# Filling the constant one-rows of the key stacks by DMA instead of GpSimd memsets, with the start-up semaphore counts renumbered

A Trainium2 kernel in raw Bass, reviewed for correctness before it was run.

## The reference

~~~python
import numpy as np
import jax
import jax.numpy as jnp
def _softmax(x, axis=-1):
    return jax.nn.softmax(x, axis=axis)
def _gelu(x):
    return jax.nn.gelu(x, approximate=True)
def _silu(x):
    return jax.nn.silu(x)
def _sigmoid(x):
    return jax.nn.sigmoid(x)
def _layernorm(x, axis=-1, eps=1e-05):
    m = jnp.mean(x, axis=axis, keepdims=True)
    v = jnp.var(x, axis=axis, keepdims=True)
    return (x - m) / jnp.sqrt(v + eps)
def _scatter_add(tgt, idx, src, axis=0):
    return tgt.at[idx].add(src)
def _segment_sum(src, seg, n):
    return jax.ops.segment_sum(src, seg, n)
kernel_name = 'mk_seq_postln_d2_jaxref_r8_7e7147'
def setup_inputs(seed: int=0):
    np.random.seed(seed)
    _w = jnp.asarray
    def _L0_attn_setup():
        import jax, jax.numpy as jnp
        import numpy as np
        N_HEADS = 16
        key = jax.random.key(seed)
        k1, k2, k3 = jax.random.split(key, 3)
        B, T, C = (4, 256, 128)
        x = jax.random.normal(k1, (B, T, C), dtype=jnp.float32)
        w_qkv = jax.random.normal(k2, (C, 3 * C), dtype=jnp.float32) * (1.0 / np.sqrt(C))
        w_out = jax.random.normal(k3, (C, C), dtype=jnp.float32) * (1.0 / np.sqrt(C))
        return {'x': x, 'w_qkv': w_qkv, 'w_out': w_out}
    _L0_attn_in = _L0_attn_setup()
    def _L0_ffn_setup():
        import jax, jax.numpy as jnp
        import numpy as np
        D_IN, D_HID = (128, 512)
        def _ternary(key, shape):
            return jax.random.randint(key, shape, -1, 2).astype(jnp.float32)
        def _tlin(x, w, s):
            return jnp.einsum('bsi,oi->bso', x, w) * s
        key = jax.random.key(seed)
        ks = jax.random.split(key, 12)
        inv = lambda fan: 1.0 / np.sqrt(fan).astype(np.float32)
        return {'x': jax.random.normal(ks[0], (4, 256, D_IN), dtype=jnp.float32), 'w1_w': _ternary(ks[1], (D_HID, D_IN)), 'w1_s': jax.random.uniform(ks[2], (D_HID,), dtype=jnp.float32) * inv(D_IN), 'w2_w': _ternary(ks[3], (D_HID, D_IN)), 'w2_s': jax.random.uniform(ks[4], (D_HID,), dtype=jnp.float32) * inv(D_IN), 'h1_w': _ternary(ks[5], (D_HID, D_HID)), 'h1_s': jax.random.uniform(ks[6], (D_HID,), dtype=jnp.float32) * inv(D_HID), 'h2_w': _ternary(ks[7], (D_HID, D_HID)), 'h2_s': jax.random.uniform(ks[8], (D_HID,), dtype=jnp.float32) * inv(D_HID), 'w3_w': _ternary(ks[9], (D_IN, D_HID)), 'w3_s': jax.random.uniform(ks[10], (D_IN,), dtype=jnp.float32) * inv(D_HID)}
    _L0_ffn_in = _L0_ffn_setup()
    def _L1_attn_setup():
        import jax, jax.numpy as jnp
        import numpy as np
        B, S, DIM = (2, 1024, 128)
        NH, NKV, HD = (16, 4, 64)
        GROUPS = NH // NKV
        CHUNK = 128
        THETA = 10000.0
        def _slopes(h):
            return jnp.asarray([2.0 ** (-8.0 / h * (i + 1)) for i in range(h)], dtype=jnp.float32)
        def _rope_tables(s, d):
            inv = 1.0 / THETA ** (np.arange(0, d, 2, dtype=np.float64) / d)
            freqs = np.outer(np.arange(s, dtype=np.float64), inv)
            emb = np.concatenate([freqs, freqs], axis=-1)
            return (jnp.asarray(np.cos(emb), jnp.float32), jnp.asarray(np.sin(emb), jnp.float32))
        def _apply_rope(x, cos, sin):
            x1, x2 = jnp.split(x, 2, axis=-1)
            rot = jnp.concatenate([-x2, x1], axis=-1)
            return x * cos + rot * sin
        def _lightning_attn(q, k, v, slopes, chunk):
            b, h, s, d = q.shape
            nc = s // chunk
            t = jnp.arange(chunk, dtype=jnp.float32)
            sl = slopes[:, None, None]
            mask = jnp.where(t[:, None] >= t[None, :], jnp.exp(-sl * (t[:, None] - t[None, :])), 0.0)
            q_dec = jnp.exp(-slopes[:, None] * (t + 1.0))[..., None]
            k_dec = jnp.exp(-slopes[:, None] * (chunk - 1.0 - t))[..., None]
            blk_dec = jnp.exp(-slopes * chunk)[None, :, None, None]
            def to_chunks(x):
                return x.reshape(b, h, nc, chunk, d).transpose(2, 0, 1, 3, 4)
            qc, kc, vc = (to_chunks(q), to_chunks(k), to_chunks(v))
            def step(kv, inp):
                qi, ki, vi = inp
                scores = jnp.einsum('bhtd,bhsd->bhts', qi, ki) * mask
                o = jnp.einsum('bhts,bhsd->bhtd', scores, vi) + jnp.einsum('bhtd,bhde->bhte', qi * q_dec, kv)
                kv = blk_dec * kv + jnp.einsum('bhtd,bhte->bhde', ki * k_dec, vi)
                return (kv, o)
            kv0 = jnp.zeros((b, h, d, d), q.dtype)
            _, outs = jax.lax.scan(step, kv0, (qc, kc, vc))
            return outs.transpose(1, 2, 0, 3, 4).reshape(b, h, s, d)
        key = jax.random.key(seed)
        k0, k1, k2, k3, k4 = jax.random.split(key, 5)
        x = jax.random.normal(k0, (B, S, DIM), jnp.float32)
        Wq = jax.random.normal(k1, (NH * HD, DIM), jnp.float32) * 0.02
        Wk = jax.random.normal(k2, (NKV * HD, DIM), jnp.float32) * 0.02
        Wv = jax.random.normal(k3, (NKV * HD, DIM), jnp.float32) * 0.02
        Wo = jax.random.normal(k4, (DIM, NH * HD), jnp.float32) * 0.02
        return {'x': x, 'Wq': Wq, 'Wk': Wk, 'Wv': Wv, 'Wo': Wo}
    _L1_attn_in = _L1_attn_setup()
    def _L1_ffn_setup():
        import jax, jax.numpy as jnp
        import numpy as np
        B, P, D, D_MLP, E, K = (2, 256, 128, 512, 8, 2)
        key = jax.random.key(seed)
        k_x, k_g, k_in, k_out = jax.random.split(key, 4)
        s_in = 1.0 / np.sqrt(D).astype(np.float32)
        s_out = 1.0 / np.sqrt(D_MLP).astype(np.float32)
        return {'x': jax.random.normal(k_x, (B, P, D), dtype=jnp.float32), 'W_gate': jax.random.normal(k_g, (D, E), dtype=jnp.float32) * s_in, 'W_in': jax.random.normal(k_in, (E, D, D_MLP), dtype=jnp.float32) * s_in, 'b_in': jnp.zeros((E, D_MLP), dtype=jnp.float32), 'W_out': jax.random.normal(k_out, (E, D_MLP, D), dtype=jnp.float32) * s_out, 'b_out': jnp.zeros((E, D), dtype=jnp.float32)}
    _L1_ffn_in = _L1_ffn_setup()
    _d = {'L0_attn_x': _L0_attn_in['x'], 'L0_attn_w_qkv': _L0_attn_in['w_qkv'], 'L0_attn_w_out': _L0_attn_in['w_out'], 'L0_ffn_w1_w': _L0_ffn_in['w1_w'], 'L0_ffn_w1_s': _L0_ffn_in['w1_s'], 'L0_ffn_w2_w': _L0_ffn_in['w2_w'], 'L0_ffn_w2_s': _L0_ffn_in['w2_s'], 'L0_ffn_h1_w': _L0_ffn_in['h1_w'], 'L0_ffn_h1_s': _L0_ffn_in['h1_s'], 'L0_ffn_h2_w': _L0_ffn_in['h2_w'], 'L0_ffn_h2_s': _L0_ffn_in['h2_s'], 'L0_ffn_w3_w': _L0_ffn_in['w3_w'], 'L0_ffn_w3_s': _L0_ffn_in['w3_s'], 'L1_attn_Wq': _L1_attn_in['Wq'], 'L1_attn_Wk': _L1_attn_in['Wk'], 'L1_attn_Wv': _L1_attn_in['Wv'], 'L1_attn_Wo': _L1_attn_in['Wo'], 'L1_ffn_W_gate': _L1_ffn_in['W_gate'], 'L1_ffn_W_in': _L1_ffn_in['W_in'], 'L1_ffn_b_in': _L1_ffn_in['b_in'], 'L1_ffn_W_out': _L1_ffn_in['W_out'], 'L1_ffn_b_out': _L1_ffn_in['b_out']}
    _x0 = _d['L0_attn_x']
    _d['L0_attn_x'] = jax.random.normal(jax.random.fold_in(jax.random.key(seed), 1), (4, 1024, 128), dtype=_x0.dtype)
    del _x0
    return _d
def reference(L0_attn_x, L0_attn_w_qkv, L0_attn_w_out, L0_ffn_w1_w, L0_ffn_w1_s, L0_ffn_w2_w, L0_ffn_w2_s, L0_ffn_h1_w, L0_ffn_h1_s, L0_ffn_h2_w, L0_ffn_h2_s, L0_ffn_w3_w, L0_ffn_w3_s, L1_attn_Wq, L1_attn_Wk, L1_attn_Wv, L1_attn_Wo, L1_ffn_W_gate, L1_ffn_W_in, L1_ffn_b_in, L1_ffn_W_out, L1_ffn_b_out):
    def _L0_attn_ref(x, w_qkv, w_out):
        import jax, jax.numpy as jnp
        import numpy as np
        N_HEADS = 16
        B, T, C = x.shape
        H = N_HEADS
        D = C // H
        qkv = x @ w_qkv
        q, k, v = jnp.split(qkv, 3, axis=-1)
        q = q.reshape(B, T, H, D).transpose(0, 2, 1, 3)
        k = k.reshape(B, T, H, D).transpose(0, 2, 1, 3)
        v = v.reshape(B, T, H, D).transpose(0, 2, 1, 3)
        scale = 1.0 / np.sqrt(D)
        scores = jnp.einsum('bhqd,bhkd->bhqk', q, k) * scale
        causal = jnp.tril(jnp.ones((T, T), dtype=bool))
        scores = jnp.where(causal[None, None, :, :], scores, -jnp.inf)
        weights = jax.nn.softmax(scores, axis=-1)
        out = jnp.einsum('bhqk,bhkd->bhqd', weights, v)
        out = out.transpose(0, 2, 1, 3).reshape(B, T, C)
        return out @ w_out
    def _L0_ffn_ref(x, w1_w, w1_s, w2_w, w2_s, h1_w, h1_s, h2_w, h2_s, w3_w, w3_s):
        import jax, jax.numpy as jnp
        import numpy as np
        D_IN, D_HID = (128, 512)
        def _ternary(key, shape):
            return jax.random.randint(key, shape, -1, 2).astype(jnp.float32)
        def _tlin(x, w, s):
            return jnp.einsum('bsi,oi->bso', x, w) * s
        h = jax.nn.silu(_tlin(x, w1_w, w1_s)) * _tlin(x, w2_w, w2_s)
        h = jax.nn.gelu(_tlin(h, h1_w, h1_s), approximate=False)
        h = jax.nn.gelu(_tlin(h, h2_w, h2_s), approximate=False)
        return _tlin(h, w3_w, w3_s)
    def _L1_attn_ref(x, Wq, Wk, Wv, Wo):
        import jax, jax.numpy as jnp
        import numpy as np
        B, S, DIM = (2, 1024, 128)
        NH, NKV, HD = (16, 4, 64)
        GROUPS = NH // NKV
        CHUNK = 128
        THETA = 10000.0
        def _slopes(h):
            return jnp.asarray([2.0 ** (-8.0 / h * (i + 1)) for i in range(h)], dtype=jnp.float32)
        def _rope_tables(s, d):
            inv = 1.0 / THETA ** (np.arange(0, d, 2, dtype=np.float64) / d)
            freqs = np.outer(np.arange(s, dtype=np.float64), inv)
            emb = np.concatenate([freqs, freqs], axis=-1)
            return (jnp.asarray(np.cos(emb), jnp.float32), jnp.asarray(np.sin(emb), jnp.float32))
        def _apply_rope(x, cos, sin):
            x1, x2 = jnp.split(x, 2, axis=-1)
            rot = jnp.concatenate([-x2, x1], axis=-1)
            return x * cos + rot * sin
        def _lightning_attn(q, k, v, slopes, chunk):
            b, h, s, d = q.shape
            nc = s // chunk
            t = jnp.arange(chunk, dtype=jnp.float32)
            sl = slopes[:, None, None]
            mask = jnp.where(t[:, None] >= t[None, :], jnp.exp(-sl * (t[:, None] - t[None, :])), 0.0)
            q_dec = jnp.exp(-slopes[:, None] * (t + 1.0))[..., None]
            k_dec = jnp.exp(-slopes[:, None] * (chunk - 1.0 - t))[..., None]
            blk_dec = jnp.exp(-slopes * chunk)[None, :, None, None]
            def to_chunks(x):
                return x.reshape(b, h, nc, chunk, d).transpose(2, 0, 1, 3, 4)
            qc, kc, vc = (to_chunks(q), to_chunks(k), to_chunks(v))
            def step(kv, inp):
                qi, ki, vi = inp
                scores = jnp.einsum('bhtd,bhsd->bhts', qi, ki) * mask
                o = jnp.einsum('bhts,bhsd->bhtd', scores, vi) + jnp.einsum('bhtd,bhde->bhte', qi * q_dec, kv)
                kv = blk_dec * kv + jnp.einsum('bhtd,bhte->bhde', ki * k_dec, vi)
                return (kv, o)
            kv0 = jnp.zeros((b, h, d, d), q.dtype)
            _, outs = jax.lax.scan(step, kv0, (qc, kc, vc))
            return outs.transpose(1, 2, 0, 3, 4).reshape(b, h, s, d)
        b, s, _ = x.shape
        q = (x @ Wq.T).reshape(b, s, NH, HD).transpose(0, 2, 1, 3)
        k = (x @ Wk.T).reshape(b, s, NKV, HD).transpose(0, 2, 1, 3)
        v = (x @ Wv.T).reshape(b, s, NKV, HD).transpose(0, 2, 1, 3)
        cos, sin = _rope_tables(s, HD)
        q = _apply_rope(q, cos, sin)
        k = _apply_rope(k, cos, sin)
        k = jnp.repeat(k, GROUPS, axis=1)
        v = jnp.repeat(v, GROUPS, axis=1)
        out = _lightning_attn(q, k, v, _slopes(NH), CHUNK)
        out = out.transpose(0, 2, 1, 3).reshape(b, s, NH * HD)
        return out @ Wo.T
    def _L1_ffn_ref(x, W_gate, W_in, b_in, W_out, b_out):
        import jax, jax.numpy as jnp
        import numpy as np
        B, P, D, D_MLP, E, K = (2, 256, 128, 512, 8, 2)
        gate_logits = jnp.einsum('bpd,de->bpe', x, W_gate)
        top_w, top_idx = jax.lax.top_k(gate_logits, K)
        top_w = jax.nn.softmax(top_w, axis=-1)
        combine = jnp.einsum('bpke,bpk->bpe', jax.nn.one_hot(top_idx, E, dtype=x.dtype), top_w)
        out = jnp.zeros_like(x)
        for e in range(E):
            h = jax.nn.gelu(jnp.einsum('bpd,dm->bpm', x, W_in[e]) + b_in[e], approximate=False)
            y = jnp.einsum('bpm,md->bpd', h, W_out[e]) + b_out[e]
            out = out + combine[..., e, None] * y
        return out
    x = L0_attn_x
    x = _layernorm(x + _L0_attn_ref(x, L0_attn_w_qkv, L0_attn_w_out), axis=-1)
    x = _layernorm(x + _L0_ffn_ref(x, L0_ffn_w1_w, L0_ffn_w1_s, L0_ffn_w2_w, L0_ffn_w2_s, L0_ffn_h1_w, L0_ffn_h1_s, L0_ffn_h2_w, L0_ffn_h2_s, L0_ffn_w3_w, L0_ffn_w3_s), axis=-1)
    x = _layernorm(x + _L1_attn_ref(x, L1_attn_Wq, L1_attn_Wk, L1_attn_Wv, L1_attn_Wo), axis=-1)
    x = _layernorm(x + _L1_ffn_ref(x, L1_ffn_W_gate, L1_ffn_W_in, L1_ffn_b_in, L1_ffn_W_out, L1_ffn_b_out), axis=-1)
    return x
_drawn_inputs = setup_inputs
def setup_inputs(seed=0):
    import zlib
    import numpy as np
    out = dict(_drawn_inputs(seed))
    spreads = {'L1_ffn_b_in': (0.0, 0.1), 'L1_ffn_b_out': (0.0, 0.1)}
    factors = {'L0_ffn_w1_w': 3.378,
     'L0_ffn_w1_s': 5.553,
     'L0_ffn_w2_w': 3.269,
     'L0_ffn_w2_s': 5.12,
     'L0_ffn_h1_w': 3.311,
     'L0_ffn_h1_s': 6.304,
     'L0_ffn_h2_w': 3.126,
     'L0_ffn_h2_s': 4.635,
     'L0_ffn_w3_w': 3.45,
     'L0_ffn_w3_s': 5.805}
    for name, (base, spread) in spreads.items():
        noise = np.random.default_rng([zlib.crc32(name.encode()), seed]).standard_normal(out[name].shape)
        drawn = base * np.exp(spread * noise) if base else spread * noise
        out[name] = jnp.asarray(drawn.astype(out[name].dtype))
    for name, factor in factors.items():
        out[name] = (out[name] * factor).astype(out[name].dtype)
    return out
~~~

## The kernel before

This version passed the check below.

Parts that the change does not touch are left out, as marked.

~~~python
import math
from contextlib import ExitStack
import numpy as np
import concourse.bass as bass
from concourse import mybir
F32 = mybir.dt.float32
BF16 = mybir.dt.bfloat16
U32 = mybir.dt.uint32
ALU = mybir.AluOpType
ACT = mybir.ActivationFunctionType
AX = mybir.AxisListType
P = 128
B, T, C = 4, 1024, 128
NT = B * T
EPS = 1e-5
H0, D0 = 16, 8
HQ = 4
NU = B * (H0 // HQ)
KT = T // P
QC = T // 512
PARTS = 3
SROWS = PARTS * PARTS * D0
MROW = 96
SCALE0 = float(D0) ** -0.5
NEG = -1.0e30
NBANK = 3
NSLOT = 12
def exp_plan():
    groups = []
    for qc in range(QC):
        q0 = 512 * qc
        for kt in range(4 * qc + 1):
            groups.append((qc, [[(h, kt, q0, 512, 0)] for h in range(HQ)]))
        a = 4 * qc
        groups.append((qc, [[(h, a + 1, q0 + 128, 384, 0), (h, a + 3, q0 + 384, 128, 384)] for h in range(HQ)]))
        groups.append((qc, [[(h, a + 2, q0 + 256, 256, 256 * (h % 2)) for h in (g, g + 1)] for g in (0, 2)]))
    return groups
# ... lines 38 to 45 left out
GROUPS = exp_plan()
NG = len(GROUPS)
STEPS = [s for _, g in GROUPS for s in g]
NS = len(STEPS)
DIAGONAL = [g for g, (_, st) in enumerate(GROUPS) if any(x[2] == x[1] * P for y in st for x in y)]
GROUP_OF = [g for g, (_, steps) in enumerate(GROUPS) for _ in steps]
HALF_GROUP = 1 + max(g for g, (_, st) in enumerate(GROUPS) if any(min(x[1] * P, x[2]) < 512 for y in st for x in y))
FIRST_STEP = [GROUP_OF.index(g) for g in range(NG)]
ITEMS = max_plan()
NI = len(ITEMS) + 1
KEYS_ITEM = min(k for k, (_, _, k0, _) in enumerate(ITEMS) if k0)
HALF_ITEM = min(k for k, (qt, _, _, _) in enumerate(ITEMS) if qt >= 4)
assert NS % NBANK == 0 and NS % NSLOT == 0 and NI % 2 == 0
CHAIN_SLOT = 7
EARLY = 3
PER_GROUP = [HALF_ITEM - EARLY, 3, 2, 2, 2, 2, 3]
assert HALF_GROUP <= CHAIN_SLOT < NG - 1 and sum(PER_GROUP) + EARLY == NI - 1
def max_work(g, first, before_last, last):
    if g == NG - 1 and not (before_last or last):
        return [(2, k) for k in range(EARLY)]
    if last or g >= len(PER_GROUP):
        return []
    at = EARLY + sum(PER_GROUP[:g])
    return [(1, k) for k in range(0 if first and g == 0 else at, at + PER_GROUP[g])]
H1, KV1, D1 = 16, 4, 64
HALF = 64
NSTEP = 4
LATE = ["wo0", "w1", "w2", "h12", "w3", "s1", "s2", "sh1", "sh2", "s3", "wq", "wk", "wv", "wo1", "wo1s",
        "mask1", "qdec", "kdec", "bdec", "wgate", "b_in", "iota",
        "before", "token", "region", "upto", "multiples", "number"]
ARENA = 40128
NEAR = 36960
NE, TOPK = 8, 2
REGION = NT + P
NTILE = (TOPK * NT + NE * (P - 1)) // P
ROW = C + 2
XG = 12
GAP = 6
AHEAD = 40
LATER = max(AHEAD, NTILE - AHEAD)
WHOLE = 6
NEAR_END = 3
ENDED = NTILE - 16 - GAP
assert 6 + 2 * NE <= AHEAD - GAP - XG and P * AHEAD + NE * (P - 1) <= TOPK * B * P * (T // P - 2)
def program(nc, a, out):
    with ExitStack() as ctx:
        def sb(name, shape, dt=F32):
            return ctx.enter_context(nc.sbuf_tensor(name, shape, dt))
        def sem(name):
            return ctx.enter_context(nc.semaphore(name))
        banks = ctx.enter_context(nc.psum_tensor("banks", [P, 8, 512], F32))
        q_parts = nc.dram_tensor("q_parts", [NU, HQ, PARTS * D0, T], BF16, kind="Internal").ap()
        k_parts = nc.dram_tensor("k_parts", [NU, HQ, PARTS * D0, T], BF16, kind="Internal").ap()
        rows = nc.dram_tensor("rows", [NE * REGION + NE * P, ROW], F32, kind="Internal").ap()
        best = nc.dram_tensor("best", [TOPK * NT + 2 * NE * P, C], F32, kind="Internal").ap()
        att_t = nc.dram_tensor("att_t", [NU, HQ, D0, T], F32, kind="Internal").ap()
        att_s = nc.dram_tensor("att_s", [NU, HQ, D0, T], F32, kind="Internal").ap()
# ... lines 103 to 137 left out
        x3_rows = both_rows.rearrange("p (a b c) -> p a b c", a=TOPK, b=B)
        view = carve(arena, NEAR)
        vnat = view([P, NU, KT, HQ * D0])
        xT = view([P, 2 * B, 512])
        qk3 = [[view([P, PARTS, 512], BF16) for w in range(2)] for p in range(2)]
        rest = [view([P, 2, 512]) for p in range(2)]
        sq = [view([P, HQ, T], BF16) for p in range(2)]
        sk = [view([P, HQ, T], BF16) for p in range(2)]
        va = [view([P, KT, HQ, 32]) for p in range(2)]
        pe_ = view([P, NSLOT, 512])
        mx = view([P, 2, KT, HQ])
        mm = view([P, KT, HQ])
        mr = view([P, KT, HQ])
        m3 = view([P, KT, HQ, PARTS], BF16)
        mrows = view([P, T], BF16)
        CST = 3
        s_cst = sem("s_cst")
        s_w = sem("s_w")
        s_wq = sem("s_wq")
        s_late = sem("s_late")
        s_init = sem("s_init")
        s_xT = [sem(f"s_xT{n}") for n in range(2 * B)]
        s_proj = sem("s_proj")
        s_q1 = sem("s_q1")
        s_r1 = sem("s_r1")
        s_q2 = sem("s_q2")
        s_q3 = sem("s_q3")
        s_q4 = sem("s_q4")
        s_v = sem("s_v")
        s_sc = [sem(f"s_sc{p}") for p in range(2)]
        s_sk = [sem(f"s_sk{p}") for p in range(2)]
        s_st = [[sem(f"s_st{p}{i}") for i in ("0", "1q", "1k")] for p in range(2)]
        s_va = sem("s_va")
        s_qk = sem("s_qk")
        s_exp = sem("s_exp")
        s_tri = sem("s_tri")
        s_hold = sem("s_hold")
        s_pv = sem("s_pv")
        s_it = sem("s_it")
        s_itc = sem("s_itc")
        s_m = sem("s_m")
# ... lines 179 to 192 left out
        NCH = 2 * B
        ONE = 16 * PARTS
        AMONG = {4: (5, 0), 6: (5, 1), 8: (5, 2), 10: (6, 0), 12: (6, 1), 14: (6, 2), 16: (7, 0), 19: (7, 1)}
        BEHIND = {2: (4, 0), 4: (4, 1), 6: (5, 0), 8: (5, 1), 12: (6, 0), 14: (6, 1), 17: (7, 0)}
# ... lines 197 to 200 left out
        def proj_before(n, i):
            return [divmod(m, 3) for m in range(3 * n + i) if proj_at(*divmod(m, 3)) == proj_at(n, i)][-1:]
        q_dst = q_parts.rearrange("(b j) h (a d) t -> b a (j h) d t", b=B, a=PARTS)
        k_dst = k_parts.rearrange("(b j) h (a d) t -> b a (j h) d t", b=B, a=PARTS)
        def units(eng, unit):
            for u in range(2):
# ... lines 207 to 253 left out
        NITER = T // P + 2
# ... lines 255 to 270 left out
        STEPS_TAB = 30
# ... lines 272 to 276 left out
        STEPS_PLAN = 19
# ... lines 278 to 418 left out
        def layernorm(tp, tag, need, src, dst, dst_free, mid=None, share=1.0):
# ... lines 420 to 423 left out
            tp.do("dve", f"var{tag}", [f"aggr{tag}"], lambda: nc.vector.tensor_scalar(
                var[:, :], mv[:, :, 1], EPS, share ** -2, ALU.add, ALU.mult))
            tp.do("pool", f"rstd{tag}", [f"var{tag}"], lambda: nc.gpsimd.tensor_tensor(
                rstd[:, :], var[:, :], minus_half[:, :], ALU.pow))
            if mid:
# ... lines 429 to 441 left out
        def body(tp):
# ... lines 443 to 538 left out
            def scale_v(n):
                for kp in range(2):
                    tp.do("pool", f"vdec{n}{kp}", [f"vn{n // 2}", f"grow{n - 2}" if n >= 2 else (f"grow{n + 2}", 1)],
                          lambda: nc.gpsimd.tensor_tensor(
                        v_dec[:, n % 2, kp, :, :].rearrange("p g (i d) -> p g i d", i=4),
                        v_nat[:, n, 2 * kp:2 * kp + 2, :].rearrange("p (g o) d -> p g o d", o=1)
# ... lines 545 to 579 left out
            def scores1(n):
                for kp in range(2):
                    tp.do("pool", f"qdec{n}{kp}", [f"rot{4 * kp + 3}", f"attn{n - 2}" if n >= 2 else (f"attn{n + 2}", 1)],
                          lambda: nc.gpsimd.tensor_tensor(
                        q_dec[:, n % 2, 4 * kp:4 * kp + 4, :, :],
                        q_all[:, 4 * kp:4 * kp + 4, n * P:(n + 1) * P].rearrange("p i (b t) -> p i b t", b=2),
# ... lines 586 to 724 left out
            def choose():
# ... lines 726 to 736 left out
                tp.do("dve", "gap", ["top"], lambda: nc.vector.tensor_tensor(
                    expd, top8[:, :, 1], top8[:, :, 0], ALU.subtract))
                tp.do("pool", "exp", ["gap"], lambda: nc.gpsimd.tensor_tensor(
                    wgt[:, 1, :], euler[:, :], expd, ALU.pow))
                tp.do("dve", "indexf", ["index"], lambda: nc.vector.tensor_copy(idxf, idx8))
# ... lines 742 to 745 left out
            def shares():
                tp.do("dve", "denom", ["exp"], lambda: nc.vector.tensor_scalar(
                    wgt[:, 0, :], wgt[:, 1, :], 1.0, None, ALU.add))
                tp.do("dve", "first", ["denom"], lambda: nc.vector.reciprocal(wgt[:, 0, :], wgt[:, 0, :]))
                tp.do("dve", "second", ["first"], lambda: nc.vector.tensor_tensor(
                    wgt[:, 1, :], wgt[:, 1, :], wgt[:, 0, :], ALU.mult))
            def route():
# ... lines 753 to 803 left out
            for g in range(TOPK * B):
                tp.do("pool", f"scatter{g}", ["slot", "weight", "x3_again"], lambda: nc.gpsimd.indirect_dma_start(
                    out=rows, out_offset=bass.IndirectOffsetOnAxis(sent[:, g:g + 1], 0),
                    in_=x3_rows[:, g // B, g % B, :], in_offset=None), line="scat", apart=(g == 0))
                slot(4 + g, "pool")
            tp.pad_banks()
        def prepare(me):
            if me == "pool":
                nc.gpsimd.memset(chosen.rearrange("p g e -> p (g e)"), 0.0).then_inc(s_init, 1)
                nc.gpsimd.memset(ones, 1.0).then_inc(s_init, 1)
                nc.gpsimd.memset(euler[:, :], math.e).then_inc(s_init, 1)
                nc.gpsimd.memset(state.rearrange("p b i d -> p (b i d)"), 0.0).then_inc(s_init, 1)
            if me == "dve":
                nc.vector.tensor_copy(below, late["before"][:, :]).then_inc(s_init, 1)
                nc.vector.tensor_copy(base, late["region"][:, :]).then_inc(s_init, 1)
            if me == "sp":
                nc.sync.dma_start(w_in[:, :, 0:512], a["w_in"].rearrange("e p m -> p e m")).then_inc(s_experts, 16)
                nc.sync.dma_start(w_in[:, :, 512:512 + C], a["b_dn"]).then_inc(s_experts, 16)
        def rear(e, me):
# ... lines 823 to 828 left out
                e.wait_ge(s, v)
            e.sem_inc(s_off, 1)
            if me == "sp":
                for g in range(NE):
                    e.dma_start(rows[NE * REGION + g * P:NE * REGION + (g + 1) * P, :],
                                a["padding"][(NE + g) * P:(NE + g + 1) * P, :]).then_inc(s_pad, 16)
                e.wait_ge(s_ta, QC * NU)
                for h in range(HQ):
                    for to, at in ((att_t, 32 * h), (att_s, 32 * h + D0)):
                        e.dma_start(to[NU - 1, h, :, 512:T], ta[at:at + D0, 1, :]).then_inc(s_att_end, 16)
            e.wait_ge(s_off, 5)
            dry = Tape(None, me, 0, {"pre", "front", "rear"}, None)
            body(dry)
            def run(it, live, tiles=None):
                tp = Tape(e, me, it, live, dry)
                tp.tiles = tiles
                body(tp)
                tp.flush()
            run(0, set())
            run(1, {"pre", "front"})
            e.wait_ge(s_init, 16)
            for s, v in [(s_att_end, 1)] + [(s_att[q], NU - q) for q in range(QC)]:
                e.wait_ge(s, 16 * 2 * HQ * v)
            with e.Fori(2, NITER - 2) as it:
                run(it, {"pre", "front", "rear"})
            run(NITER - 2, {"front", "rear"})
            if me == "sp":
                e.wait_ge(s_line["pe"], (NITER - 2) * dry.count["pe"] + dry.where["hid2_3"][1])
                e.dma_start(w_dn, a["w_dn"].rearrange("e p m c -> p e (m c)")).then_inc(s_experts, 16)
            tiles = Tiles(e, me)
            if me == "sp":
                tiles.gap_rows()
                e.wait_ge(s_line["pe"], (NITER - 2) * dry.count["pe"] + dry.where["down0"][1])
                for j in range(4):
                    tiles.gap_weights(j)
            run(NITER - 1, {"rear"}, tiles)
            experts(e, me, tiles)
        class Tiles:
            def __init__(self, e, me):
                self.e, self.me = e, me
                self.chain, self.fns = self.steps()
            def steps(self):
# ... lines 871 to 943 left out
                def back(J, k):
                    e.wait_ge(s_y, XG * J + k + 1)
                    e.sem_inc(s_hold, 1)
                    nc.gpsimd.indirect_dma_start(
                        out=best, out_offset=bass.IndirectOffsetOnAxis(x_g[:, k, C:C + 1].bitcast(U32), 0),
                        in_=y_g[:, k, :], in_offset=None).then_inc(s_back[k], 16)
# ... lines 950 to 1050 left out
            def gap_back(self):
                if self.me == "pool":
                    for j in range(GAP):
                        self.e.wait_ge(s_gy, j + 1)
                        self.e.sem_inc(s_hold, 1)
                        nc.gpsimd.indirect_dma_start(
                            out=best, out_offset=bass.IndirectOffsetOnAxis(gx[:, j, C:C + 1].bitcast(U32), 0),
                            in_=gx[:, j, 0:C], in_offset=None).then_inc(s_gback, 16)
# ... lines 1059 to 1101 left out
        def experts(e, me, tiles):
# ... lines 1103 to 1126 left out
            def scales(c):
                e.wait_ge(s_d, 4 * c + 4)
                nc.gpsimd.tensor_tensor(rstd_e[:, c, :], var_e[:, c, :], minus_half[:, :], ALU.pow).then_inc(s_rstd4, 1)
                nc.gpsimd.tensor_scalar(less_e[:, c, :], mv_e[:, c, :, 0], -1.0, None, ALU.mult).then_inc(s_rstd4, 1)
                e.wait_ge(s_rstd4, 3 * c + 2)
                nc.gpsimd.tensor_tensor(less_e[:, c, :], less_e[:, c, :], rstd_e[:, c, :], ALU.mult).then_inc(s_rstd4, 1)
            averages = iter([(c, part) for c in range(NEAR_END) for part in range(3)])
            table_parts = tile_table() if me == "dve" else iter(())
# ... lines 1135 to 1167 left out
            if me == "pool":
                for c in range(NEAR_END - 1, last - 1):
                    scales(c)
                e.wait_ge(s_d, 4 * (last - 1) + 4)
                nc.gpsimd.tensor_tensor(rstd_e[:, last - 1, :], var_e[:, last - 1, :], minus_half[:, :], ALU.pow)\
                    .then_inc(s_rstd4, 1)
            if me == "act":
# ... lines 1175 to 1384 left out
            step(v.tensor_scalar(t_row, t_row, t_start[:, 0:1], None, ALU.add))
            yield
            ready()
            step(v.tensor_copy(table[:, 0:LATER], t_expert))
            yield
            ready()
            step(v.tensor_copy(table[:, LATER:2 * LATER], t_row))
            yield
            assert n[0] == STEPS_TAB
        @block.sync
        def _(e):
            e.dma_start(wqkv[:, :], a["w_qkv"]).then_inc(s_wq, 16)
            def tokens(n):
                e.dma_start(xT[:, n, :], a["xT"][:, n * 512:(n + 1) * 512]).then_inc(s_xT[n], 16)
            for n in range(2):
                tokens(n)
            for dst, src in ((ident[:, :], a["ident"]), (pe_[:, 0, 0:P], a["mask_qk"]), (pe_[:, 1, 0:P], a["mask_kq"])):
                e.dma_start(dst, src).then_inc(s_w, 16)
            for n in range(2, NCH):
                tokens(n)
            def store_k(n):
                b, p = divmod(n, 2)
                e.wait_ge(s_q2, 2 * n + 2)
                if n < 2:
                    e.wait_ge(s_q3, 2 * n + 2)
                else:
                    e.wait_ge(s_q4, 2 * (n - 2) + 2)
                for r in range(PARTS):
                    e.dma_start(k_dst[b, r, :, :, p * 512:(p + 1) * 512], qk3[p][1][:, r, :]).then_inc(s_sk[p], 16)
            def stacks(u, p, half):
                cols = slice(512 * half, 512 * half + 512)
                n = PARTS * D0
                for r in range(PARTS):
                    turn = r * D0
                    for at, lo, hi in ((0, turn, n), (n - turn, 0, turn))[:2 if r else 1]:
                        e.dma_start(sq[p][r * n + at:r * n + at + hi - lo, :, cols],
                                    q_parts[u, :, lo:hi, cols].rearrange("h r t -> r h t"))\
                            .then_inc(s_st[p][half], 16)
                for r in range(PARTS):
                    e.dma_start(sk[p][r * n:r * n + n, :, cols], k_parts[u, :, :, cols].rearrange("h r t -> r h t"))\
                        .then_inc(s_st[p][2 * half], 16)
            def max_rows(u, p):
                e.wait_ge(s_itc, NI * (u + 1))
                for h in range(HQ // 2 if isinstance(u, int) and u == 0 else HQ):
                    e.dma_start(sq[p][MROW:MROW + PARTS, h, :], mrows[h * PARTS:(h + 1) * PARTS, :])\
                        .then_inc(s_mrow, 16)
            for n in range(2):
                store_k(n)
            e.wait_ge(s_init, 9)
            for half in range(2):
                e.wait_ge(s_sc[half], ONE)
                e.wait_ge(s_sk[half], ONE)
                stacks(0, 0, half)
            for n in range(2, NCH):
                if n == NCH - 1:
                    max_rows(0, 0)
                store_k(n)
                if n in (5, 6):
                    stacks(1, 1, n - 5)
            for n in LATE:
                e.dma_start(late[n][:], a[n]).then_inc(s_late, 16)
            for p in range(2):
                e.wait_ge(s_sc[p], ONE * B)
                e.wait_ge(s_sk[p], ONE * B)
            def weighted(v, qc):
                e.wait_ge(s_ta, QC * v + qc + 1)
                for h in range(HQ):
                    for to, at in ((att_t, 32 * h), (att_s, 32 * h + D0)):
                        e.dma_start(to[v, h, :, qc * 512:(qc + 1) * 512], ta[at:at + D0, qc, :])\
                            .then_inc(s_att[qc], 16)
            def unit(u, p, first, last, i):
                more = not (isinstance(u, int) and u >= NU - 2)
                if not first:
                    weighted(u - 1, 1)
                weighted(u, 0)
# ... lines 1460 to 1471 left out
            def first_in(b, s_in, done):
                e.wait_ge(s_att[0], 16 * 2 * HQ * done)
                e.dma_start(sum_c[:, b, :], sum_v[:, b, 0:P]).then_inc(s_in, 16)
                e.dma_start(att_c[:, b, :], att_v[:, b, 0:P]).then_inc(s_in, 16)
# ... lines 1476 to 1479 left out
        def _(e):
# ... lines 1481 to 1509 left out
            def item(u, p, k, i=None):
# ... lines 1511 to 1519 left out
                for at, h in enumerate(hs):
                    col = at * n if len(hs) == 4 else at * 512
                    dst = pair[k % 2].rearrange("p a c -> p (a c)")[:, col:col + n]
                    diag = k0 + n > qt * P
                    ins = columns4(dst, sq[p][0:MROW, h, qt * P:(qt + 1) * P], sk[p][0:MROW, h, k0:k0 + n],
                                   True, not diag)
                    if diag:
                        ins = columns4(dst[:, n - P:n], identb, mask_qk[:, :], False, True)
                ins.then_inc(s_it, 1)
            def turn_max(u):
# ... lines 1530 to 1533 left out
                for qt in range(KT):
                    ins = nc.tensor.transpose(dst[0:HQ * PARTS, qt * P:(qt + 1) * P],
                                              m3[:, qt, :, :].rearrange("p h r -> p (h r)"), identb[:, :])
                ins.then_inc(s_it, 1)
            def scores(u, p, steps):
                for s in steps:
# ... lines 1540 to 1542 left out
                    for h, kt, q0, n, at in STEPS[s]:
                        ins = columns4(bank[:, at:at + n], sk[p][0:MROW + PARTS, h, kt * P:(kt + 1) * P],
                                       sq[p][0:MROW + PARTS, h, q0:q0 + n], True, True)
                    ins.then_inc(s_qk, 1)
            def times_v(u, p, g):
# ... lines 1548 to 1558 left out
                for rank in range(2):
                    for h in range(HQ):
                        mine = [(FIRST_STEP[g] + i, x) for i, st in enumerate(steps) for x in st if x[0] == h]
                        if rank < len(mine):
# ... lines 1563 to 1578 left out
                                           skip_group_check=True)
                ins.then_inc(s_out0, 1)
            def first_turn(bs):
                e.wait_ge(s_ln0, 7 if bs[0] == 0 else 14)
                for b in bs:
                    ins = nc.tensor.transpose(first_x[:, b, :], x_in[:, b, :], ident[:, :])
                ins.then_inc(s_out0, 1)
            e.wait_ge(s_cst, CST)
            for k in range(NI - 1):
                item(0, 0, k, 0)
                if k in AMONG:
                    project(*AMONG[k])
            turn_max(0)
            project(NCH - 1, 2)
            e.wait_ge(s_r1, 2 * NCH)
            e.wait_ge(s_v, NCH)
            def unit(u, p, first, last, i):
                for g in range(NG):
                    if g == 0:
                        e.wait_ge(s_mrow, 16 * HQ * (u + 1))
                    steps = range(FIRST_STEP[g], FIRST_STEP[g] + len(GROUPS[g][1]))
                    items = max_work(g, first, isinstance(u, int) and u == NU - 2, last)
                    def next_item():
                        ahead, k = items.pop(0)
                        item(u + ahead, p if ahead == 2 else 1 - p, k, i + 1 if ahead == 2 else i + p)
                    for n in range(2):
                        scores(u, p, steps[2 * n:2 * n + 2])
                        if items:
                            next_item()
                    if last and g == 7:
                        first_turn(range(B - 1))
                    if g or not first:
                        times_v(*((u, p, g - 1) if g else (u - 1, 1 - p, NG - 1)))
                    if last and g == 4:
                        first_product(range(B - 1))
                    if last and g == NG - 2:
                        first_product(range(B - 1, B))
                    while items:
                        next_item()
                    if not last and g == CHAIN_SLOT:
                        turn_max(u + 1)
# ... lines 1620 to 1625 left out
        def _(e):
# ... lines 1627 to 1632 left out
            def chunk(n):
# ... lines 1634 to 1640 left out
                if n == NCH - 1:
                    e.wait_ge(s_itc, NI)
                    for h in range(HQ // 2, HQ):
                        e.dma_start(sq[0][MROW:MROW + PARTS, h, :], mrows[h * PARTS:(h + 1) * PARTS, :])\
                            .then_inc(s_mrow, 16)
                for w in range(2):
# ... lines 1647 to 1650 left out
            for n in range(NCH):
                chunk(n)
            def unit(u, p, first, last, i):
                for s in range(NS):
                    e.wait_ge(s_qk, NS * u + s + 1)
# ... lines 1656 to 1658 left out
                    nc.scalar.activation(pe_[:, s % NSLOT, :], score[s % NBANK], ACT.Exp, scale=SCALE0)\
                        .then_inc(s_exp, 1)
                    if s == FIRST_STEP[1] and not first:
                        take_out(u - 1, 1)
                    if s == FIRST_STEP[4]:
# ... lines 1664 to 1670 left out
            def take_out(u, qc):
                e.wait_ge(s_pv, NG * u + (3 if qc == 0 else NG))
                if not (isinstance(u, int) and u == 0):
                    e.wait_ge(s_att[qc], 16 * 2 * HQ * u)
                nc.scalar.copy(ta[:, qc, :], pv_bank).then_inc(s_ta, 1)
            units(e, unit)
# ... lines 1677 to 1680 left out
        def _(e):
            for x in (sq[0], sk[0]):
                nc.vector.memset(x.rearrange("p h t -> p (h t)").bitcast(F32), 0.0).then_inc(s_init, 1)
            e.wait_ge(s_w, 16 * 3)
            for dst, src in ((identb, ident[:, :]), (mask_qk, pe_[:, 0, 0:P]), (mask_kq, pe_[:, 1, 0:P])):
                nc.vector.tensor_copy(dst[:, :], src).then_inc(s_cst, 1)
            def remainder(n, w):
                e.wait_ge(s_q1, 2 * n + w + 1)
                if n >= 2:
                    e.wait_ge(s_q2, 2 * (n - 2) + w + 1)
                    if n < 4:
                        e.wait_ge(s_q3, 2 * (n - 2) + w + 1)
                    else:
                        e.wait_ge(s_q4, 2 * (n - 4) + w + 1)
                nc.vector.tensor_tensor(rest[n % 2][:, w, :], proj_bank(n, w), qk3[n % 2][w][:, 0, :],
                                        ALU.subtract).then_inc(s_r1, 1)
            for n in range(2):
                for w in range(2):
                    remainder(n, w)
                for w in range(2):
                    e.wait_ge(s_q2, 2 * n + w + 1)
                    nc.vector.tensor_tensor(qk3[n][w][:, 2, :], rest[n][:, w, :], qk3[n][w][:, 1, :], ALU.subtract)\
                        .then_inc(s_q3, 1)
            for n in range(2, 4):
                for w in range(2):
                    remainder(n, w)
            e.wait_ge(s_init, 9)
            def top(u, k):
                qt, hs, k0, n = ITEMS[k]
                e.wait_ge(s_it, NI * u + k + 1)
                src = pair[k % 2].rearrange("p a c -> p (a c)")
                if len(hs) == 4:
                    src = src[:, 0:4 * n].rearrange("p (h c) -> p h c", c=n)
                else:
                    src = pair[k % 2][:, :, 0:n]
                nc.vector.tensor_reduce(mx[:, 1 if k0 else 0, qt, hs[0]:hs[-1] + 1], src, AX.X, ALU.max)\
                    .then_inc(s_itc, 1)
            def chain(u):
                e.wait_ge(s_itc, NI * u + NI - 1)
                if not (isinstance(u, int) and u == 0):
                    e.wait_ge(s_it, NI * u)
                nc.vector.tensor_tensor(mm, mx[:, 0, :, :], mx[:, 1, :, :], ALU.max).then_inc(s_m, 1)
                e.wait_ge(s_m, 5 * u + 1)
                nc.vector.tensor_scalar(m3[:, :, :, 0], mm, -1.0, None, ALU.mult).then_inc(s_m, 1)
                e.wait_ge(s_m, 5 * u + 2)
                nc.vector.scalar_tensor_tensor(out=mr, in0=mm, scalar=-1.0, in1=m3[:, :, :, 0],
                                               op0=ALU.mult, op1=ALU.subtract).then_inc(s_m, 1)
# ... lines 1728 to 1732 left out
            def rows(u):
                k = NI - 1
                e.wait_ge(s_it, NI * u + k + 1)
                if not (isinstance(u, int) and u == 0):
                    e.wait_ge(s_mrow, 16 * HQ * u)
                src = pair[k % 2].rearrange("p a c -> p (a c)").bitcast(BF16)
                nc.vector.tensor_copy(mrows[0:HQ * PARTS, :], src[0:HQ * PARTS, 0:T])\
                    .then_inc(s_itc, 1)
            for k in range(NI - 1):
# ... lines 1742 to 1746 left out
            remainder(NCH - 1, 1)
            def unit(u, p, first, last, i):
                for g in range(NG):
                    items = max_work(g, first, isinstance(u, int) and u == NU - 2, last)
                    for ahead, k in items:
                        top(u + ahead, k)
# ... lines 1753 to 1774 left out
                for b in range(lo, hi):
                    ins = nc.vector.bn_aggr(mv[:, b, :], stats[:, b, 0:6])
                ins.then_inc(s_ln0, 1)
                e.wait_ge(s_ln0, n + 5)
                nc.vector.tensor_scalar(var[:, bs], mv[:, bs, 1], EPS, None, ALU.add).then_inc(s_ln0, 1)
                e.wait_ge(s_pow0, 1 if lo == 0 else 2)
                for b in range(lo, hi):
                    ins = nc.vector.tensor_scalar(x_in[:, b, :], x_in[:, b, :], mv[:, b, 0:1], rstd[:, b:b + 1],
                                                  ALU.subtract, ALU.mult)
                ins.then_inc(s_ln0, 1)
            first_norm(0, B - 1, s_in0, 0)
            first_norm(B - 1, B, s_in1, 7)
            rear(e, 'dve')
        @block.gpsimd
        def _(e):
            for p in range(2):
                nc.gpsimd.memset(va[p], 1.0).then_inc(s_init, 1)
            for x in (sq[1], sk[1]):
                nc.gpsimd.memset(x.rearrange("p h t -> p (h t)").bitcast(F32), 0.0).then_inc(s_init, 1)
            nc.gpsimd.memset(mx, -3.0e38).then_inc(s_init, 1)
            e.wait_ge(s_init, 7)
            for p in range(2):
                nc.gpsimd.memset(sk[p][MROW:MROW + PARTS, :, :], 1.0).then_inc(s_init, 1)
            e.wait_ge(s_init, 9)
            nc.gpsimd.memset(minus_half, -0.5).then_inc(s_init, 1)
            def lay_v(u, p):
                if not (isinstance(u, int) and u < 2):
                    e.wait_ge(s_pv, NG * (u - 1))
                nc.gpsimd.tensor_copy(va[p][:, :, :, 0:D0],
                                      vnat[:, bass.ds(u, 1), :, :].rearrange("p u t (h d) -> p (u t) h d", h=HQ))\
                    .then_inc(s_va, 1)
            def store(n):
                b, p = divmod(n, 2)
                for r in range(PARTS):
                    e.dma_start(q_dst[b, r, :, :, p * 512:(p + 1) * 512], qk3[p][0][:, r, :]).then_inc(s_sc[p], 16)
            for n in range(2):
                e.wait_ge(s_q2, 2 * n + 1)
                e.wait_ge(s_q3, 2 * n + 1)
                store(n)
            e.wait_ge(s_v, 2)
            lay_v(0, 0)
            lay_v(1, 1)
            for n in range(2, NCH):
                for w in range(2):
                    e.wait_ge(s_q2, 2 * n + w + 1)
                    nc.gpsimd.tensor_tensor(qk3[n % 2][w][:, 2, :], rest[n % 2][:, w, :], qk3[n % 2][w][:, 1, :],
                                            ALU.subtract).then_inc(s_q4, 1)
                e.wait_ge(s_q4, 2 * (n - 2) + 1)
                store(n)
            e.wait_ge(s_v, NCH)
            def triangle(u, g):
# ... lines 1826 to 1831 left out
                blocks = flat.rearrange("p (s c) -> p s c", c=P)
                if places == [0, 256]:
                    views = [blocks[:, 0:4 * len(steps):2, :]]
                else:
                    views = [blocks[:, at // P:4 * len(steps):4, :] for at in places]
                for v in views:
                    ins = nc.gpsimd.affine_select(out=v, in_=v, compare_op=ALU.is_ge, fill=0.0, base=0,
                                                  pattern=[[0, v.shape[1]], [1, P]], channel_multiplier=-1)
                ins.then_inc(s_tri, 1)
            def unit(u, p, first, last, i):
                for g in range(NG):
                    if last and g == 7:
                        first_pow(0, B - 1, 6)
                    if last and g == NG - 1:
                        first_pow(B - 1, B, 13)
                    if g in DIAGONAL:
                        triangle(u, g)
                    if g == 5 and not first and not last:
                        lay_v(u + 1, 1 - p)
            def first_pow(lo, hi, done):
                e.wait_ge(s_init, 10)
                e.wait_ge(s_ln0, done)
                nc.gpsimd.tensor_tensor(rstd[:, lo:hi], var[:, lo:hi], minus_half[:, lo:hi], ALU.pow).then_inc(s_pow0, 1)
            units(e, unit)
            rear(e, 'pool')
def layouts(x):
    a = {}
    f32 = np.float32
    a["xT"] = x["L0_attn_x"].reshape(NT, C).T
    a["x"] = x["L0_attn_x"]
    a["w_qkv"] = x["L0_attn_w_qkv"]
    a["wo0"] = x["L0_attn_w_out"]
    a["w1"], a["w2"] = x["L0_ffn_w1_w"].T, x["L0_ffn_w2_w"].T
    h1, h2, a["w3"] = (x[f"L0_ffn_{n}_w"].T.reshape(4, P, -1).transpose(1, 0, 2) for n in ("h1", "h2", "w3"))
    a["h12"] = np.stack([h1, h2], 1)
    a["s1"], a["s2"], a["sh1"], a["sh2"] = (x[f"L0_ffn_{n}_s"].reshape(4, P).T for n in ("w1", "w2", "h1", "h2"))
    a["s3"] = np.broadcast_to(x["L0_ffn_w3_s"], (P, C))
    order = np.array([[4 * (2 * kp + g) + i for g in range(2)] for kp in range(2) for i in range(4)])
    wq = x["L1_attn_Wq"].reshape(H1, D1, C)
    wk = x["L1_attn_Wk"].reshape(KV1, D1, C)
    a["wq"], a["wk"] = wq[order].reshape(8, P, C).transpose(2, 0, 1), wk.reshape(2, P, C).transpose(2, 0, 1)
# ... lines 1873 to 1878 left out
    a["cos"] = np.tile(np.cos(ang), (2, 1)).astype(f32)
    a["sin"] = np.tile((np.sin(ang) * sign).reshape(D1, T // P, 1, P), (2, 1, 2, 1)).reshape(P, 2 * T).astype(f32)
# ... lines 1881 to 1885 left out
    a["mask1"] = np.tile(np.stack([np.where(gap >= 0, np.exp(-slope[h] * np.maximum(gap, 0)), 0.0) for h in heads], 1)
                         .reshape(HALF, H1 * HALF), (2, 1)).astype(f32)
    a["qdec"] = np.exp(-slope[order][:, :, None] * (t + 1.0)).repeat(D1, 1).transpose(1, 0, 2).astype(f32)
    a["kdec"] = np.tile(np.exp(-slope[None, :] * (HALF - 1.0 - t)[:, None]), (2, 1)).astype(f32)
    a["bdec"] = np.exp(-slope[order] * HALF).repeat(D1, 1).T.astype(f32)
    a["wgate"] = x["L1_ffn_W_gate"]
    a["w_in"] = x["L1_ffn_W_in"]
    a["b_in"] = x["L1_ffn_b_in"].reshape(8, 4, P).transpose(2, 0, 1).reshape(P, 32)
    a["w_dn"] = x["L1_ffn_W_out"].reshape(8, 4, P, C).transpose(0, 2, 1, 3)
    a["b_dn"] = np.broadcast_to(x["L1_ffn_b_out"], (P, 8, C))
    p = np.arange(P)
    a["before"] = (p[:, None] < p[None, :]).astype(f32)
    group = np.arange(TOPK * B)
    a["token"] = ((group // B) * NT + group % B - B * P + B * p[:, None]).astype(f32)
    a["region"] = np.broadcast_to(REGION * np.arange(NE, dtype=f32), (P, NE))
    a["upto"] = np.broadcast_to(np.tril(np.ones((NE, NE), f32)), (P, NE, NE))
    a["multiples"] = np.broadcast_to(P * np.arange(NT // P, dtype=f32), (P, NT // P))
    a["number"] = np.broadcast_to(np.arange(LATER, dtype=f32), (P, LATER))
    padding = np.zeros((2 * NE * P, ROW), np.uint32)
    padding[:, C] = TOPK * NT + np.arange(2 * NE * P)
    a["padding"] = padding.view(f32)
    a["iota"] = np.broadcast_to(np.arange(8, dtype=f32), (P, 8))
    eye = np.eye(P, dtype=np.float32)
    a["ident"] = eye
    upper = np.where(np.arange(P)[:, None] >= np.arange(P)[None, :], 0.0, NEG)
    a["mask_qk"] = upper.astype(f32)
    a["mask_kq"] = upper.T.astype(f32)
    return {k: np.ascontiguousarray(v) for k, v in a.items()}
def kernel(**inputs):
    import concourse.bacc as bacc
    from concourse.bass_utils import run_bass_kernel_spmd
    nc = bacc.Bacc("TRN2", target_bir_lowering=False, num_devices=1)
    arrays = layouts({k: np.asarray(v) for k, v in inputs.items()})
    aps = {k: nc.dram_tensor(f"in_{k}", v.shape, mybir.dt.from_np(v.dtype), kind="ExternalInput").ap()
           for k, v in arrays.items()}
    out = nc.dram_tensor("out_0", (B, T, C), F32, kind="ExternalOutput").ap()
    program(nc, aps, out)
    r = run_bass_kernel_spmd(nc, [{f"in_{k}": v for k, v in arrays.items()}], core_ids=[0])
    return r.results[0]["out_0"]
~~~

## The change

The three rows of ones that let the score matmul subtract the row maximum were written into both key stacks by two GpSimd memsets, and other engines waited for those. The change loads them on the sync queue from a small constant input holding pairs of bf16 ones, with a semaphore of its own that TensorE waits for just before the first scores. GpSimd's start-up becomes shorter and loses two waits, and the remaining initialisation counts are lowered to match.

~~~diff
--- before.py
+++ after.py
@@ -154,9 +154,9 @@
         s_cst = sem("s_cst")
         s_w = sem("s_w")
         s_wq = sem("s_wq")
         s_late = sem("s_late")
-        s_init = sem("s_init")
+        s_init, s_units = sem("s_init"), sem("s_units")
         s_xT = [sem(f"s_xT{n}") for n in range(2 * B)]
         s_proj = sem("s_proj")
         s_q1 = sem("s_q1")
         s_r1 = sem("s_r1")
@@ -845,9 +845,9 @@
                 body(tp)
                 tp.flush()
             run(0, set())
             run(1, {"pre", "front"})
-            e.wait_ge(s_init, 16)
+            e.wait_ge(s_init, 14)
             for s, v in [(s_att_end, 1)] + [(s_att[q], NU - q) for q in range(QC)]:
                 e.wait_ge(s, 16 * 2 * HQ * v)
             with e.Fori(2, NITER - 2) as it:
                 run(it, {"pre", "front", "rear"})
@@ -1401,8 +1401,12 @@
             for dst, src in ((ident[:, :], a["ident"]), (pe_[:, 0, 0:P], a["mask_qk"]), (pe_[:, 1, 0:P], a["mask_kq"])):
                 e.dma_start(dst, src).then_inc(s_w, 16)
             for n in range(2, NCH):
                 tokens(n)
+            e.wait_ge(s_init, 8)
+            for p in range(2):
+                e.dma_start(sk[p][MROW:MROW + PARTS, :, :].rearrange("p h t -> p (h t)").bitcast(F32), a["unit_rows"])\
+                    .then_inc(s_units, 16)
             def store_k(n):
                 b, p = divmod(n, 2)
                 e.wait_ge(s_q2, 2 * n + 2)
                 if n < 2:
@@ -1429,9 +1433,9 @@
                     e.dma_start(sq[p][MROW:MROW + PARTS, h, :], mrows[h * PARTS:(h + 1) * PARTS, :])\
                         .then_inc(s_mrow, 16)
             for n in range(2):
                 store_k(n)
-            e.wait_ge(s_init, 9)
+            e.wait_ge(s_init, 8)
             for half in range(2):
                 e.wait_ge(s_sc[half], ONE)
                 e.wait_ge(s_sk[half], ONE)
                 stacks(0, 0, half)
@@ -1595,8 +1599,10 @@
             def unit(u, p, first, last, i):
                 for g in range(NG):
                     if g == 0:
                         e.wait_ge(s_mrow, 16 * HQ * (u + 1))
+                        if first:
+                            e.wait_ge(s_units, 32)
                     steps = range(FIRST_STEP[g], FIRST_STEP[g] + len(GROUPS[g][1]))
                     items = max_work(g, first, isinstance(u, int) and u == NU - 2, last)
                     def next_item():
                         ahead, k = items.pop(0)
@@ -1703,9 +1709,9 @@
                         .then_inc(s_q3, 1)
             for n in range(2, 4):
                 for w in range(2):
                     remainder(n, w)
-            e.wait_ge(s_init, 9)
+            e.wait_ge(s_init, 8)
             def top(u, k):
                 qt, hs, k0, n = ITEMS[k]
                 e.wait_ge(s_it, NI * u + k + 1)
                 src = pair[k % 2].rearrange("p a c -> p (a c)")
@@ -1791,12 +1797,8 @@
                 nc.gpsimd.memset(va[p], 1.0).then_inc(s_init, 1)
             for x in (sq[1], sk[1]):
                 nc.gpsimd.memset(x.rearrange("p h t -> p (h t)").bitcast(F32), 0.0).then_inc(s_init, 1)
             nc.gpsimd.memset(mx, -3.0e38).then_inc(s_init, 1)
-            e.wait_ge(s_init, 7)
-            for p in range(2):
-                nc.gpsimd.memset(sk[p][MROW:MROW + PARTS, :, :], 1.0).then_inc(s_init, 1)
-            e.wait_ge(s_init, 9)
             nc.gpsimd.memset(minus_half, -0.5).then_inc(s_init, 1)
             def lay_v(u, p):
                 if not (isinstance(u, int) and u < 2):
                     e.wait_ge(s_pv, NG * (u - 1))
@@ -1848,9 +1850,9 @@
                         triangle(u, g)
                     if g == 5 and not first and not last:
                         lay_v(u + 1, 1 - p)
             def first_pow(lo, hi, done):
-                e.wait_ge(s_init, 10)
+                e.wait_ge(s_init, 8)
                 e.wait_ge(s_ln0, done)
                 nc.gpsimd.tensor_tensor(rstd[:, lo:hi], var[:, lo:hi], minus_half[:, lo:hi], ALU.pow).then_inc(s_pow0, 1)
             units(e, unit)
             rear(e, 'pool')
@@ -1903,8 +1905,9 @@
     a["number"] = np.broadcast_to(np.arange(LATER, dtype=f32), (P, LATER))
     padding = np.zeros((2 * NE * P, ROW), np.uint32)
     padding[:, C] = TOPK * NT + np.arange(2 * NE * P)
     a["padding"] = padding.view(f32)
+    a["unit_rows"] = np.full((PARTS, HQ * T // 2), 0x3F803F80, np.uint32).view(f32)
     a["iota"] = np.broadcast_to(np.arange(8, dtype=f32), (P, 8))
     eye = np.eye(P, dtype=np.float32)
     a["ident"] = eye
     upper = np.where(np.arange(P)[:, None] >= np.arange(P)[None, :], 0.0, NEG)
~~~

## The check

The check is the build for the chip, then a run in the instruction-level simulator with its race detector on. The run must end, and the outputs must be finite and agree with the reference within bounds. The ways it can end:

A. it passes
B. a data race: two accesses to the same memory (SBUF, PSUM or DRAM) that nothing orders, a PSUM bank conflict among them
C. a semaphore race: a wait that different increments can meet, or an increment or clear that is not ordered with a wait and can change what the wait sees
D. deadlock or hang: instructions wait on each other for ever, whether the build finds the cycle, the simulator stops, or the run times out
E. NaN or inf turns up in an output or on the way
F. wrong values: finite, but they differ from the reference by more than the check allows
G. a read of memory that was never written or still holds another tile's data, or an access out of bounds
H. the build refuses the kernel: no space, an operand or instruction that the hardware rules do not allow, or a check of the builder such as low-precision accumulation
I. the chip stops the program with an error

## The review, before the run

**Counts on `s_init`.** VectorE gives 2 (`sq[0]`, `sk[0]`). GpSimd gives 2 (`va`), 2 (`sq[1]`, `sk[1]`), 1 (`mx`) and 1 (`minus_half`). The total is 8, and none of the eight stands behind a wait on `s_init`. `prepare` adds 4 on GpSimd and 2 on VectorE, giving 14. The waits for 8 on sync, VectorE and in `first_pow`, and the wait for 14 in `rear`, are therefore full counts.

A `prepare` increment cannot stand in for one of the eight. VectorE passes its own wait for 8 first, and GpSimd passes the one in `first_pow`. No shown wait keeps an old number.

**Deadlock.** Sync now waits for 8 before `store_k(0)`. The token, weight and mask loads are issued before that, and all eight increments run unconditionally at the start. No cycle.

**One-rows, write side.** The DMA writes `sk[p][MROW:MROW + PARTS, :, :]`, partitions 96–98. The full memsets of `sk[0]` and `sk[1]` come first, ordered by `e.wait_ge(s_init, 8)`. `stacks` writes partitions 0–71, so it is disjoint. Later stacks also stay below 72, so the rows remain valid for every unit.

**One-rows, read side.** `item` reads `sk[p][0:MROW]`, partitions 0–95, and cannot meet the DMA. `scores` reads up to 98. Before it, `if first: e.wait_ge(s_units, 32)` asks for both DMAs (16 + 16), so no partial count can satisfy it. Unit 1 uses `sk[1]` later on the same TensorE stream. Later reuse of the arena follows TensorE's progress, and so follows this wait.

**Shape and value.** The destination is `[3, 4 * 1024]` bf16, viewed as `[3, 2048]` F32. `unit_rows` is `(3, HQ * T // 2)` = `(3, 2048)` float32. The word `0x3F803F80` is two bf16 ones; read as float32 it is finite, about 1.002. Both sides have one dtype, so the sync queue needs no cast. Numerics are unchanged.

**`minus_half`.** GpSimd writes it and reads it; `first_pow` keeps a wait that covers the eighth increment.

**`mx`, `sq`, zero rows.** VectorE waits for 8 before `top`, which covers the `mx` memset. TensorE learns of the zero rows through sync's wait, then `stacks`, then `s_st`.

**Least trusted place: `va`.** The old GpSimd waits for 7 and 9 also stood between `nc.gpsimd.memset(va[p], 1.0)` and `lay_v`, which overwrites `va[p][:, :, :, 0:D0]`. Both waits are gone.

What remains before `lay_v(0, 0)` is `s_q2` ≥ 3, `s_q3` ≥ 3 and `s_v` ≥ 2. These come from the projection chain, and nothing shown in it depends on the GpSimd memsets. The order of the two writes now rests on GpSimd's program order alone.

On the chip this likely holds. By the Trainium skill's GPSIMD Engine Reference, each core serves its own sixteen partitions and starts the next instruction after finishing its share of the last. Both writes span the same partitions, so no core overtakes another on the same bytes.

Whether the race detector accepts it is less certain. The kernel uses self-waits for GpSimd read-after-write (`e.wait_ge(s_rstd4, 3 * c + 2)`). It even has a VectorE self-wait on `s_q3` in `remainder`, where only write-after-read is at stake. Against that, TensorE writes one PSUM region twice with no wait, as in `item` with the mask matmul. Two ordered writes of one in-order engine involve no stale read, unlike the cases where a self-wait is known to matter.

TensorE's read of the ones in `va` is ordered independently. Sync's wait for 8 covers the memset, and the stack DMAs carry that to TensorE.

**Build.** One more semaphore and one 24 KiB input. The partition slice, rearrange and bitcast follow forms already in use.

Chances: A 0.54, B 0.38, C 0.02, D 0.02, E 0.005, F 0.01, G 0.005, H 0.015, I 0.005.

Forecast: A

## The result

The version failed with a data race.

~~~text
RaceCondition: Single-core race (core 0)
WRITE(arena) without proper synchronization with prior op WRITE(arena) which is Pool instruction #5, but this WRITE is only synchronized with Pool instructions through #4.
Prior Instruction I-25584 :  PL Memset out=[dt.float32@arena_set+21504:[[40128, 128], [1, 1024]]] mode=Const constant=1065353216  update:S[s_init]++1
Current Instruction I-25601 :  PL TensorCopy wait:S[s_v]>=2 out=[dt.float32@arena_set+21504:[[40128, 128], [32, 32], [1, 8]]] in=[dt.float32@arena_set:[[40128, 128], [1, 256]]]  update:S[s_va]++1
~~~

## The repair

A later version passed the same check. Against the failing version:

~~~diff
--- before.py
+++ after.py
@@ -1793,18 +1793,19 @@
             rear(e, 'dve')
         @block.gpsimd
         def _(e):
             for p in range(2):
                 nc.gpsimd.memset(va[p], 1.0).then_inc(s_init, 1)
             for x in (sq[1], sk[1]):
                 nc.gpsimd.memset(x.rearrange("p h t -> p (h t)").bitcast(F32), 0.0).then_inc(s_init, 1)
             nc.gpsimd.memset(mx, -3.0e38).then_inc(s_init, 1)
             nc.gpsimd.memset(minus_half, -0.5).then_inc(s_init, 1)
+            e.wait_ge(s_init, 8)
             def lay_v(u, p):
                 if not (isinstance(u, int) and u < 2):
                     e.wait_ge(s_pv, NG * (u - 1))
                 nc.gpsimd.tensor_copy(va[p][:, :, :, 0:D0],
                                       vnat[:, bass.ds(u, 1), :, :].rearrange("p u t (h d) -> p (u t) h d", h=HQ))\
                     .then_inc(s_va, 1)
             def store(n):
                 b, p = divmod(n, 2)
                 for r in range(PARTS):
~~~

## Why

**The two writes.** The prior instruction is a Pool memset with constant 1065353216, which is 0x3F800000, the fp32 value 1.0. It covers 1024 elements per partition. `va[p]` has shape `[P, KT, HQ, 32]`, and 8 · 4 · 32 = 1024, so this is `nc.gpsimd.memset(va[p], 1.0)`.

The offset fits the first of the two. Summing the views before `va` in fp32 words gives 4096 (`vnat`) + 4096 (`xT`) + 3072 (`qk3`) + 2048 (`rest`) + 4096 (`sq`) + 4096 (`sk`) = 21504, if `carve` lays views out in order.

The current instruction carries `wait:S[s_v]>=2` and reads 256 elements from offset 0. That is `lay_v(0, 0)` reading unit 0 of `vnat`. It writes 32 runs of 8 at a step of 32, the slice `va[p][:, :, :, 0:D0]`. So it overwrites part of what the memset wrote.

**What used to order them.** Before the change, GpSimd waited on its own completion semaphore between the two. At `e.wait_ge(s_init, 7)`, the seven increments were 2 from VectorE, 2 for `va`, 2 for `sq[1]` and `sk[1]`, and 1 for `mx`. That wait therefore proved both `va` memsets complete. `e.wait_ge(s_init, 9)` repeated the proof.

The change moved the one-rows to a DMA and deleted those waits along with the memsets they served. Their second effect, protecting `lay_v`, went too.

**What was left.** Between the memset and `lay_v(0, 0)`, GpSimd waits only on `s_q2`, `s_q3` and `s_v`. In the code shown, VectorE's `s_q3` increments for `n < 2` come before its own `e.wait_ge(s_init, 8)`, so they carry no news of the memsets. Sync's wait for 8 reaches GpSimd by no path before this point.

The tool says the same: the copy "is only synchronized with Pool instructions through #4", while the memset is #5. The detector did not take program order on GpSimd as ordering these two writes.

**The repair.** It is one added line, `e.wait_ge(s_init, 8)`, after the last GpSimd memset and before `lay_v`. Eight is the full count: 2 from VectorE and 2 + 2 + 1 + 1 from GpSimd. At eight, both `va` memsets have completed whatever the order of arrival.

Eight is the whole total; a wait for a smaller count would prove the `va` memsets only by relying on the order in which the increments arrive. The line restores a true completion wait and so cures the missing order. It adds no cycle, because VectorE's two memsets stand first in its block.

Nothing else differs in the repair. The DMA of `unit_rows`, `s_units` with its wait for 32, and the renumbered counts of 8 and 14 all stayed and passed.

**Not settled.** Only one report is shown. `lay_v(1, 1)` over `va[1]` lacked the same order, but no run shows a report for it. The message does not say which Pool instructions are numbers 1 to 4.

## On a chip

Harm on a chip looks unlikely but is not excluded. The Trainium skill's GPSIMD Engine Reference says each core keeps to its own sixteen partitions and starts the next instruction when its share of the last is finished, and both writes cover the same partitions; it does not say whether a later write from a core could land before an earlier one. No chip run is shown; if the order did flip, ones would replace values of `v` and the attention would be wrong.

## The review in hindsight

The review found the exact place: it named `va`, the deleted waits for 7 and 9, and the fact that "the order of the two writes now rests on GpSimd's program order alone". It gave B 0.38 but forecast A.

The step that went wrong is "Two ordered writes of one in-order engine involve no stale read, unlike the cases where a self-wait is known to matter." It is true of stale reads, but it was used without proof as a reason for the detector to accept write-after-write on one engine without a wait. The support was TensorE writing one PSUM region twice in `item`, but that is an accumulating matmul pair, a different kind of access on another engine from two plain GpSimd writes to SBUF.

The nearer evidence was already cited. `remainder` makes VectorE wait on its own `s_q3` where only write-after-read is at stake, so a kernel that passes the check waits on itself even where no stale read is possible. For this pair the check asked for ordering that a semaphore proves, while the review's last argument was about whether a stale read could occur.

## What to carry to other kernels

When a wait is deleted because its visible purpose has gone, list every earlier read or write that its count proved complete, and every later instruction, on that engine or ordered behind it on another, that touches the same bytes. A wait on the engine's own semaphore can be the only thing that orders a memset with a later partial overwrite. Under this race detector, program order on GpSimd did not order two writes to the same SBUF bytes, so check each such pair for an order that a wait or an explicit drain proves, such as a completion wait. When one semaphore collects increments from several engines, only a count that cannot be reached without the needed increment proves it.
